# A change to a kernel

A Trainium2 kernel in raw Bass for eight cores. Each change is traced through the code before it is run; then its result is given, and at the end why.

## The inputs

From the reference program:

~~~python
kernel_name = 'mk_seq_postln_d1_jaxref_1024_2b0b7f'
~~~

The reference program's inputs, by name, type and shape, before any split over the cores:

~~~text
L0_attn_x: float32 [4, 4096, 1024]
L0_attn_W_in: float32 [1024, 3072]
L0_attn_b_in: float32 [3072]
L0_attn_k0: float32 [1, 1024, 128]
L0_attn_k1: float32 [1, 1024, 128]
L0_attn_gamma: float32 [1024]
L0_attn_beta: float32 [1024]
L0_attn_W_out: float32 [1024, 1024]
L0_attn_b_out: float32 [1024]
L0_ffn_norm1_w: float32 [1024]
L0_ffn_w1: float32 [4096, 1024]
L0_ffn_act_scale: float32 [1]
L0_ffn_act_bias: float32 [1]
L0_ffn_norm2_w: float32 [4096]
L0_ffn_w2: float32 [1024, 4096]
~~~

## The kernel

This version passes the check below. Parts that the changes do not touch are left out, as marked.

~~~python
import numpy as np
import ml_dtypes
import concourse.bass as bass
import concourse.mybir as mybir
from concourse.bass_utils import run_bass_kernel_spmd
F32 = mybir.dt.float32
BF16 = mybir.dt.bfloat16
F16 = mybir.dt.float16
F8 = mybir.dt.float8e4
OP = mybir.AluOpType
ACT = mybir.ActivationFunctionType
AX = mybir.AxisListType.X
BFnp = ml_dtypes.bfloat16
D = 1024
OPROJ = 3072
HID = 4096
KS = 128
TILE = 128
NHALO = 2
NT = 16
NALL = NHALO + NT
NWELEM = float(HID * D)
LEAD = 8
def _host_consts():
    t = np.arange(256)[:, None]
    f = np.arange(128)[None, :]
    turn = t * (f + 0.5)
    def wrap(p):
        p = np.mod(p, 256.0)
        p = np.where(p >= 128.0, p - 256.0, p)
        return np.where(p == -128.0, 0.0, p)
    cosp, sinp = wrap(turn + 64.0), wrap(turn + 128.0)
    blocks = [cosp[:128], sinp[:128], cosp[128:], sinp[128:],
              cosp[128:].T, sinp[128:].T, np.eye(128)]
    return {"phase": np.concatenate(blocks, axis=1).astype(BFnp)}
class Arena:
    def __init__(self, nc):
        self.nc = nc
        self.base = (nc.sbuf_base + 31) // 32 * 32
        self.total = nc.sbuf_top - self.base
        self.cur = 0
    def alloc(self, name, shape, dtype):
        per_part = int(np.prod(shape[1:])) * mybir.dt.size(dtype)
        off = (self.cur + 31) // 32 * 32
        self.cur = off + per_part
        assert self.cur <= self.total, \
            f"SBUF arena overflow at {name}: {self.cur} > {self.total}"
        return self.nc.alloc_sbuf_tensor_at(name, shape, dtype,
                                            offset=self.base + off)
def build_nc():
    nc = bass.Bass("TRN2", target_bir_lowering=False)
    def din(name, shape, dtype=F32):
        return nc.dram_tensor(name, shape, dtype, kind="ExternalInput").ap()
    x_own = din("x_own", [NT * TILE, D])
    x_halo = din("x_halo", [NHALO * TILE, D])
    hm = din("hm", [128, NHALO])
    W_in = din("W_in", [D, OPROJ])
    b_in = din("b_in", [1, OPROJ])
    kT_d = [din("k0_t", [KS, D]), din("k1_t", [KS, D])]
    gamma_t = din("gamma_t", [128, 8])
    beta_t = din("beta_t", [128, 8])
    W_out = din("W_out", [D, D])
    b_out = din("b_out", [1, D])
    nw1_r = din("nw1_r", [1, D])
    w1_t = din("w1_t", [D, HID])
    as_i = din("as_i", [1, 1])
    ab_i = din("ab_i", [1, 1])
    nw2_r = din("nw2_r", [1, HID])
    w2_t = din("w2_t", [HID, D])
    phase_d = din("c_phase", [128, 896], BF16)
    out_d = nc.dram_tensor("out", [NT * TILE, D], F32, kind="ExternalOutput").ap()
    sc_w2 = nc.dram_tensor("sc_w2", [128, 16 * D], F8, kind="Internal").ap()
    sc_nw2 = nc.dram_tensor("sc_nw2", [1, HID], BF16, kind="Internal").ap()
    sc_xp = nc.dram_tensor("sc_xp", [NT * TILE, D], BF16, kind="Internal").ap()
    ar = Arena(nc)
    A = ar.alloc
    ones_sq = A("ones_sq", [128, 128], F32)
    ones_row = A("ones_row", [1, 128], BF16)
    trig = A("trig", [128, 7 * 128], BF16)
    ident = A("ident", [128, 128], BF16)
    hm_s = A("hm_s", [128, NHALO], F32)
    gamma_s = A("gamma_s", [128, 8], F32)
    beta_s = A("beta_s", [128, 8], F32)
    cc = A("cc", [128, 4], F32)
    asab = A("asab", [128, 2], F32)
    wsum = [A(f"wsum{i}", [128, 32], F32) for i in range(2)]
    wq = [A(f"wq{i}", [128, 4], F32) for i in range(2)]
    ln = {p: A("ln" + p, [128, 5 * NALL], F32) for p in "12"}
    stat = A("stat", [128, 8 * NT], F32)
    ch = A("ch", [128, 8 * 2 * NT], F32)
    mv3 = A("mv3", [128, 8 * NT], F32)
    bnst = A("bnst", [128, 24], F32)
    ss2 = A("ss2", [128, 4 * NT], F32)
    am2 = A("am2", [128, 4 * NT], F32)
    ar.cur = (ar.cur + 31) // 32 * 32
    o_wq1 = ar.cur
    wq1 = A("wq1", [128, 8 * HID], F8)
    o_wg = ar.cur
    Wg = [A(f"Wg{g}", [128, 8 * D], BF16) for g in range(3)]
    o_wo = ar.cur
    Wo = A("Wo", [128, 8 * D], BF16)
    o_kt = ar.cur
    Ktab = [[A(f"K{k}{n}", [128, D], BF16) for n in "CI"] for k in range(2)]
    o_rows = ar.cur
    brow = [A(f"brow{g}", [128, D], BF16) for g in range(3)]
    bo = A("bo", [128, D], BF16)
    o_xr = ar.cur
    xr_own = [A(f"xr{i}", [128, D], F32) for i in range(6)]
    o_xn = ar.cur
    xn = [A(f"xn{i}", [128, D], BF16) for i in range(2)]
    v_own = [A(f"v{i}", [128, D], BF16) for i in range(3)]
    o_xnT = ar.cur
    xnT_own = [A(f"xnT{i}", [128, D], BF16) for i in range(4)]
    o_x1 = ar.cur
    x1_b = A("x1b", [128, D], BF16)
    y1 = [A(f"y1_{i}", [128, D], BF16) for i in range(3)]
    x2_b = A("x2b", [128, D], BF16)
    Pb = [A(f"Pb{i}", [128, D], BF16) for i in range(4)]
    y2 = A("y2", [128, D], BF16)
    y2T = A("y2T", [128, D], BF16)
    xpo = A("xpo", [128, D], BF16)
    lnj = A("lnj", [128, D], F8)
    kept_w = [A(f"kept{i}", [128, D], F8) for i in range(2)]
    o_stg = ar.cur
    stg = [A(f"stg{i}", [128, 1024], F32) for i in range(5)]
# ... lines 126 to 136 left out
    ar.cur = o_wg
    wq2a = A("wq2a", [128, 16 * D], F8)
    wq2b = A("wq2b", [128, 16 * D], F8)
    t2f = [A(f"t2f{i}", [128, D], F32) for i in range(4)]
    ar.cur = o_kt
# ... lines 142 to 146 left out
    xp_t = [None] + [A(f"xp{i}", [128, D], BF16) for i in (1, 2)]
    out_t = [A(f"outb{i}", [128, D], F32) for i in range(2)]
    t1 = A("t1", [128, D], F32)
    xq1 = A("xq1", [128, D], BF16)
    xp_t[0] = A("xp0", [128, D], BF16)
    xq1T = [A(f"xq1T{i}", [128, D], BF16) for i in range(2)]
    ar.cur = o_xn
    nw2r = A("nw2r", [128, HID], BF16)
    sqj = A("sqj", [128, D], BF16)
    ar.cur = o_xnT
    xq2T = [A(f"xq2T{i}", [128, D], BF16) for i in range(4)]
    ar.cur = o_x1
    q16 = [A(f"q16{i}", [128, D], F16) for i in range(2)]
    xq2o = [A(f"xq2o{i}", [128, D], BF16) for i in range(4)]
    def xr_b(j):
        return xr_head[j] if j < 3 else xr_own[(j - 3) % 6]
    def v_b(j):
        return v_head[j] if j < 5 else v_own[(j - 5) % 3]
    def xnT_b(j):
        return xnT_head[j] if j < 5 else xnT_own[(j - 5) % 4]
    from contextlib import ExitStack
    ctx = ExitStack()
    ps = [ctx.enter_context(nc.psum_tensor(f"ps{i}", [128, 1024], F32)) for i in range(4)]
    psT = [p.bitcast(BF16) for p in ps]
    def sem(name):
        return ctx.enter_context(nc.semaphore(name))
    def sems(name, n):
        return [sem(f"{name}{i}") for i in range(n)]
    from concourse.hw_specs import get_activation_tables
    sin_set = exp_set = None
    for _i, _funcs in enumerate(get_activation_tables(nc.m.arch).values()):
        fs = set(_funcs)
        if sin_set is None and ACT.Sin in fs:
            sin_set = _i
        if exp_set is None and {ACT.Identity, ACT.Square, ACT.Relu, ACT.Abs, ACT.Sign,
                                ACT.Ln, ACT.Exp}.issubset(fs):
            exp_set = _i
    MAGIC = 12582912.0
    eps5, eps8, nmagic = (cc[:, i:i + 1] for i in range(3))
    wf = {n: trig[:, i * 128:(i + 1) * 128]
          for i, n in enumerate(("f1a", "f2a", "f1b", "f2b", "i1", "i2", "ni1"))}
    def half(i, h):
        return ps[i][:, h * 512:(h + 1) * 512]
    xr_in = sems("xr_in", 9)
    phase_in, row_ld, small_in, kT_in = sem("phase_in"), sem("row_ld"), sem("small_in"), sems("kT_in", 2)
    win_in = sems("win_in", 3)
    wo_in = sem("wo_in")
    stg_in = sems("stg_in", 5)
    kept_out = sems("kept_out", 2)
    wq2b_in = sem("wq2b_in")
    ident_in, xpo_out = sem("ident_in"), sem("xpo_out")
    nw1_in, nw2_in, nw2_kept = sem("nw1_in"), sem("nw2_in"), sem("nw2_kept")
    xp_in = sems("xp_in", 3)
    out_done = sems("out_done", 2)
    row_mm, filt_mm, v_mm, x1_mm, x2_mm = (sem(n) for n in (
        "row_mm", "filt_mm", "v_mm", "x1_mm", "x2_mm"))
    f1_mm, i1_mm, f2_mm, i2_mm, o_mm, mean_mm, up_mm, down_mm = (sem(n) for n in (
        "f1_mm", "i1_mm", "f2_mm", "i2_mm", "o_mm", "mean_mm", "up_mm", "down_mm"))
    xn_turn, y2_turn, xq1_turn, xq2_turn = (sem(n) for n in (
        "xn_turn", "y2_turn", "xq1_turn", "xq2_turn"))
    cc_set, row_set, trig_set, k_set, v_raw, v_set = (sem(n) for n in (
        "cc_set", "row_set", "trig_set", "k_set", "v_raw", "v_set"))
    x1_set, x2_set, P1_set, P2_set, y1_set, y2_set, r_set = (sem(n) for n in (
        "x1_set", "x2_set", "P1_set", "P2_set", "y1_set", "y2_set", "r_set"))
    tot_set, scale_set, chain_set = (sem(n) for n in ("tot_set", "scale_set", "chain_set"))
    t1_set, am1_set, m1_set, q1_set, xq1_set = (sem(n) for n in (
        "t1_set", "am1_set", "m1_set", "q1_set", "xq1_set"))
    t2_set, am2_set, acc_set, m2_set, q2_set, xq2_set = (sem(n) for n in (
        "t2_set", "am2_set", "acc_set", "m2_set", "q2_set", "xq2_set"))
    add_set, bn_set, mv_set = (sem(n) for n in ("add_set", "bn_set", "mv_set"))
    xnh_set, xnTh_set = sem("xnh_set"), sem("xnTh_set")
    sin_done, st1_set, st2_set, job_done, w2a_done = (sem(n) for n in (
        "sin_done", "st1_set", "st2_set", "job_done", "w2a_done"))
    sq1_set, rs1_set, relu_set, relu2_set, sq2_set, rs2_set = (sem(n) for n in (
        "sq1_set", "rs1_set", "relu_set", "relu2_set", "sq2_set", "rs2_set"))
    xnT_set, y2T_set, xq1T_set, xq2T_set = (sem(n) for n in (
        "xnT_set", "y2T_set", "xq1T_set", "xq2T_set"))
    st3_set, on_set = sem("st3_set"), sem("on_set")
    ones_set, xn_set, xg_set, xadd_set, xpo_set, h_set = (sem(n) for n in (
        "ones_set", "xn_set", "xg_set", "xadd_set", "xpo_set", "h_set"))
    rounded, w2_rounded = (sem(n) for n in ("rounded", "w2_rounded"))
    NJ = 112
    def job(k):
        return ("sum", 0, k) if k < 32 else ("sum", 1, k - 32) if k < 64 else \
            ("round", 0, k - 64) if k < 96 else ("keep", 1, k - 80)
    def jobs_of(i):
        return (8 * (i - 3), 8 * (i - 2)) if i < 17 else (NJ, NJ)
    def kept(k):
        return kept_out[k % 2], 16 * ((k - 96) // 2 + 1)
    mean_step = {8: 0, 13: 1}
    def w_piece(w, n):
        if w == 0:
            c, dc = divmod(n, 8)
            return (w1_t[dc * 128:(dc + 1) * 128, c * 1024:(c + 1) * 1024],
                    wq1[:, dc * HID + c * 1024:dc * HID + (c + 1) * 1024])
        return (w2_t[n * 128:(n + 1) * 128, :],
                (wq2a, wq2b)[n // 16][:, (n % 16) * D:(n % 16 + 1) * D])
    def has_v(i):
        return LEAD - 1 <= i and i + 1 < NALL
    ring = [("filt", 0), ("filt", 1), ("t1", 0), ("filt", 2), ("filt", 3), ("t1", 1), ("row", 0),
            ("v", 0), ("t1", 2), ("v", 1), ("row", 1), ("t1", 3), ("v", 2), ("row", 2), ("t1", 4),
            ("v", 3), ("row", 3), ("t1", 5), ("v", 4), ("t1", 6), ("v", 5), ("t1", 7), ("v", 6),
            ("v", 7)]
    for i in range(1, NALL):
        ring += [("f1re", i), ("f1im", i), ("x1", i)]
        ring += [("t2", i - 2)] if i >= 4 else []
        ring += [("v", i + 1)] if has_v(i) else []
        ring += [("i1", i)]
        ring += [("f2re", i - 1), ("f2im", i - 1)] if i >= 3 else []
        ring += [("o", i - 2)] if i >= 4 else []
        ring += [("x2", i - 1)] if i >= 3 else []
        ring += [("mean", mean_step[i])] if i in mean_step else []
        ring += [("t1", i + 2)] if LEAD <= i + 2 < NALL else []
        ring += [("i2", i - 1)] if i >= 3 else []
    ring += [("f2re", 17), ("f2im", 17), ("t3", 0), ("x2", 17), ("t2", 16), ("up", 0), ("i2", 17),
             ("o", 16), ("up", 1), ("t2", 17), ("up", 2), ("t3", 1), ("up", 3), ("o", 17)]
    slot = {use: n % 4 for n, use in enumerate(ring)}
    ring_tail = {slot[use]: use for use in ring[-4:]}
    def read_out(kind, j):
        return {
            "row": (row_set, j + 1), "filt": (k_set, j + 1), "v": (v_raw, j + 1),
            "x1": (x1_set, j), "x2": (x2_set, j - 1),
            "f1re": (P1_set, 4 * j - 2), "f1im": (P1_set, 4 * j),
            "f2re": (P2_set, 4 * j - 6), "f2im": (P2_set, 4 * j - 4),
            "i1": (y1_set, j), "i2": (y2_set, j - 1), "o": (r_set, j - 1),
            "mean": (scale_set, 3 * j + 1), "up": (relu_set, j + 1),
            "t1": xnT_ready(j), "t2": (y2T_set, j - 1), "t3": (xq1T_set, j + 1),
        }[kind]
    def up_slot(t, c):
        return slot["up", c] if t == 0 else c % 2
    def down_slot(t):
        return 2 if t < NT - 1 else 0
    turns = []
    for _t in range(1, NT):
        turns += [(_t - 1, 0), (_t - 1, 1), (_t - 1, 2), (_t - 1, 3)]
        turns += [(_t + 1, None)] if _t + 1 < NT else []
    turns += [(NT - 1, c) for c in range(4)]
    def turn_half(t, c):
        return psT[3][:, D * (turns.index((t, c)) % 2):D * (turns.index((t, c)) % 2) + D]
    def xn_ready(j):
        return (xnh_set, j + 1) if j < LEAD else (xn_set, j - LEAD + 1)
    def xnT_ready(j):
        return (xnTh_set, j + 1) if j < LEAD else (xnT_set, j - LEAD + 1)
    def xr_landed(j):
        return (xr_in[6 + j], 16) if j < 3 else (xr_in[(j - 3) % 6], 16 * ((j - 3) // 6 + 1))
    def xp_landed(t):
        return xp_in[t % 3], 16 * (t // 3 + 1)
    def lncol(pre, j, k):
        return ln[pre][:, 5 * j + k:5 * j + k + 1]
    def col(buf, n, t, i):
        return buf[:, n * t + i:n * t + i + 1]
    def xsrc(j):
        return x_halo[j * TILE:(j + 1) * TILE, :] if j < NHALO else \
            x_own[(j - NHALO) * TILE:(j - NHALO + 1) * TILE, :]
    def tensor_program(e):
        def pair(kind, j):
            n = ring.index((kind, j))
            if n >= 4:
                e.wait_ge(*read_out(*ring[n - 4]))
            return slot[kind, j]
        def row(g):
            i = pair("row", g)
# ... lines 309 to 316 left out
        def filters(k):
            e.wait_ge(kT_in[k], 16)
            e.wait_ge(sin_done, 1)
            for n in range(2):
# ... lines 321 to 324 left out
                mm.then_inc(filt_mm, 1)
        def project(kind, j, g, done):
            i = pair(kind, j)
            for h in range(2):
                for c in range(8):
                    mm = e.matmul(half(i, h), xnT_b(j)[:, c * 128:(c + 1) * 128],
                                  Wg[g][:, c * D + h * 512:c * D + (h + 1) * 512],
                                  start=(c == 0), stop=(c == 7))
            mm.then_inc(done, 1)
        def turn(half_ps, src, done):
            for c in range(8):
                mm = e.transpose(half_ps[:, c * 128:(c + 1) * 128],
                                 src[:, c * 128:(c + 1) * 128], ident[:])
            mm.then_inc(done, 1)
        def turn_xn(j):
            i = pair("t1", j)
            if j == 0:
                e.wait_ge(ident_in, 16)
            e.wait_ge(*xn_ready(j))
            turn(psT[i][:, 0:D], xn[j % 2], xn_turn)
        def turn_y2(j):
            i = pair("t2", j)
            e.wait_ge(y2_set, j - 1)
            turn(psT[i][:, 0:D], y2, y2_turn)
        def turn_free(t, c):
            n = turns.index((t, c))
            if n < 2:
                e.wait_ge(*read_out(*ring_tail[3]))
            else:
                pt, pc = turns[n - 2]
                e.wait_ge(*((xq1T_set, pt + 1) if pc is None else (xq2T_set, 4 * pt + pc + 1)))
        def turn_xq1(t):
            if t < 2:
                half_ps = psT[pair("t3", t)][:, 0:D]
            else:
                half_ps = turn_half(t, None)
                turn_free(t, None)
            e.wait_ge(xq1_set, t + 1)
            turn(half_ps, xq1, xq1_turn)
        def turn_xq2(t, c):
            turn_free(t, c)
            e.wait_ge(xq2_set, 4 * t + c + 1)
            turn(turn_half(t, c), xq2o[c], xq2_turn)
        def proj_v(j):
            if j == 0:
                e.wait_ge(win_in[0], 128)
            e.wait_ge(xg_set, j + 1)
            project("v", j, 0, v_mm)
        def proj_x1(j):
            if j == 1:
                e.wait_ge(win_in[1], 128)
            project("x1", j, 1, x1_mm)
        def proj_x2(j):
            if j == NHALO:
                e.wait_ge(win_in[2], 128)
            project("x2", j, 2, x2_mm)
        def transform(re, im, j, prev, cur, done):
            for kind, a, b in ((re, "f1a", "f1b"), (im, "f2a", "f2b")):
                i = pair(kind, j)
                for h in range(2):
                    s = slice(h * 512, (h + 1) * 512)
                    e.matmul(half(i, h), wf[a], prev[:, s], start=True, stop=False)
                    mm = e.matmul(half(i, h), wf[b], cur[:, s], start=False, stop=True)
                mm.then_inc(done, 1)
        def forward1(j):
            if j == 1:
                e.wait_ge(trig_set, 3)
                e.wait_ge(v_set, 2)
            else:
                e.wait_ge(v_raw, j + 1)
            transform("f1re", "f1im", j, v_b(j - 1), v_b(j), f1_mm)
        def forward2(j):
            e.wait_ge(y1_set, j)
            transform("f2re", "f2im", j, y1[(j - 1) % 3], y1[j % 3], f2_mm)
        def inverse(kind, j, ready, n, done):
            i = pair(kind, j)
            for k, w in enumerate(("i1", "i2", "ni1", "i2")):
                e.wait_ge(ready, n + k + 1)
                for h in range(2):
                    s = slice(h * 512, (h + 1) * 512)
                    mm = e.matmul(half(i, h), wf[w], Pb[k][:, s], start=(k == 0),
                                  stop=(k == 3), skip_group_check=True)
            mm.then_inc(done, 1)
        def project_out(j):
            i = pair("o", j)
            if j == NHALO:
                e.wait_ge(wo_in, 128)
            e.wait_ge(y2T_set, j - 1)
            for h in range(2):
                for c in range(8):
                    mm = e.matmul(half(i, h), y2T[:, c * 128:(c + 1) * 128],
                                  Wo[:, c * D + h * 512:c * D + (h + 1) * 512],
                                  start=(c == 0), stop=(c == 7))
            mm.then_inc(o_mm, 1)
        def mean(w):
            i = pair("mean", w)
            e.wait_ge(tot_set, w + 1)
            e.matmul(ps[i][:, 0:1], ones_sq[:], wq[w][:, 0:1], start=True,
                     stop=True).then_inc(mean_mm, 1)
        def up(t, c):
            u = 4 * t + c
            if t == 0:
                i = pair("up", c)
            else:
                i = c % 2
                e.wait_ge(*(read_out(*ring_tail[i]) if u < 6 else (relu_set, u - 1)))
            if u == 0:
                e.wait_ge(job_done, NJ)
            if c == 0:
                e.wait_ge(xq1T_set, t + 1)
            for h in range(2):
                for dc in range(8):
                    o = dc * HID + c * 1024 + h * 512
                    mm = e.matmul(half(i, h), xq1T[t % 2][:, dc * 128:(dc + 1) * 128],
                                  wq1[:, o:o + 512], start=(dc == 0), stop=(dc == 7))
            mm.then_inc(up_mm, 1)
        def down(t, c):
            i = down_slot(t)
            if c == 0:
                if t == 0:
                    e.wait_ge(*read_out(*ring_tail[2]))
                elif t < NT - 1:
                    e.wait_ge(add_set, t)
                else:
                    e.wait_ge(relu_set, 4 * t + 3)
            if t == 0 and c < 2:
                e.wait_ge(w2a_done, 8 * (c + 1))
            elif t == 0 and c == 2:
                e.wait_ge(wq2b_in, 32)
            e.wait_ge(xq2T_set, 4 * t + c + 1)
            for h in range(2):
                for q in range(8):
                    n = c * 8 + q
                    o = (n % 16) * D + h * 512
                    mm = e.matmul(half(i, h), xq2T[c][:, q * 128:(q + 1) * 128],
                                  (wq2a, wq2b)[n // 16][:, o:o + 512],
                                  start=(c == 0 and q == 0), stop=(c == 3 and q == 7),
                                  skip_group_check=True)
            mm.then_inc(down_mm, 1)
        filters(0)
        turn_xn(0)
        filters(1)
        turn_xn(1)
        row(0)
        proj_v(0)
        turn_xn(2)
        proj_v(1)
        row(1)
        turn_xn(3)
        proj_v(2)
        row(2)
        turn_xn(4)
        proj_v(3)
        row(3)
        turn_xn(5)
        proj_v(4)
        turn_xn(6)
        proj_v(5)
        turn_xn(7)
        proj_v(6)
        proj_v(7)
        for i in range(1, NALL):
            forward1(i)
            proj_x1(i)
            if i >= 4:
                turn_y2(i - 2)
            if has_v(i):
                proj_v(i + 1)
            inverse("i1", i, P1_set, 4 * (i - 1), i1_mm)
            if i >= 3:
                forward2(i - 1)
            if i >= 4:
                project_out(i - 2)
            if i >= 3:
                proj_x2(i - 1)
            if i in mean_step:
                mean(mean_step[i])
            if LEAD <= i + 2 < NALL:
                turn_xn(i + 2)
            if i >= 3:
# ... lines 505 to 544 left out
    def vector_program(e):
        for i, val in enumerate((1e-5, 1e-8, -MAGIC)):
            e.memset(cc[:, i:i + 1], val).then_inc(cc_set, 1)
        def row(g):
            dst, scale = (brow[g], 1.0) if g < 3 else (bo, 0.5)
            e.tensor_scalar(dst[:], ps[slot["row", g]][:], scale, None, OP.mult)._wait_ge(
                row_mm, g + 1).then_inc(row_set, 1)
        def tables():
            e.tensor_scalar(trig[:, 0:512], sine[:, 0:512], 1.0, None, OP.mult)._wait_ge(
                sin_done, 1).then_inc(trig_set, 1)
            e.tensor_scalar(trig[:, 512:768], sine[:, 512:768], 1.0 / 128.0, None,
                            OP.mult).then_inc(trig_set, 1)
            e.tensor_scalar(trig[:, 768:896], sine[:, 512:640], -1.0 / 128.0, None,
                            OP.mult).then_inc(trig_set, 1)
        def filters(k):
            for n in range(2):
                e.tensor_scalar(Ktab[k][n][:], ps[slot["filt", 2 * k + n]][:], 1.0, None,
                                OP.mult)._wait_ge(filt_mm, 2 * k + n + 1).then_inc(k_set, 1)
        def normalise(j):
            if j >= 2:
                e.wait_ge(xn_turn, j - 1)
            e.tensor_scalar(xn[j % 2][:], xr_b(j)[:], lncol("1", j, 3), lncol("1", j, 4), OP.mult,
                            OP.add)._wait_ge(st1_set, 5 * (j + 1)).then_inc(xnh_set, 1)
        def take_xnT(j):
            if j == 0:
                e.wait_ge(small_in, 80)
            e.tensor_tensor(xnT_b(j)[:].rearrange("p (c r) -> p c r", c=8),
                            psT[slot["t1", j]][:, 0:D].rearrange("p (c r) -> p c r", c=8),
                            gamma_s[:].unsqueeze(2).to_broadcast([128, 8, 128]),
                            OP.mult)._wait_ge(xn_turn, j + 1).then_inc(xnTh_set, 1)
        def eval_v(j):
# ... lines 576 to 579 left out
            e.tensor_tensor(v_b(j)[:], ps[slot["v", j]][:], brow[0][:], OP.add)._wait_ge(
                v_mm, j + 1).then_inc(v_raw, 1)
            if j < NHALO:
                e.tensor_scalar(v_b(j)[:], v_b(j)[:], hm_s[:, j:j + 1], None, OP.mult)._wait_ge(
                    v_raw, j + 1).then_inc(v_set, 1)
        def eval_x1(j):
            if j >= 2:
                e.wait_ge(y1_set, j - 1)
            if j == 1:
                e.wait_ge(row_set, 4)
            e.tensor_tensor(x1_b[:], ps[slot["x1", j]][:], brow[1][:], OP.add)._wait_ge(
                x1_mm, j).then_inc(x1_set, 1)
        def eval_x2(j):
            if j >= 3:
                e.wait_ge(y2_set, j - 2)
            e.tensor_tensor(x2_b[:], ps[slot["x2", j]][:], brow[2][:], OP.add)._wait_ge(
                x2_mm, j - 1).then_inc(x2_set, 1)
        def take_y2T(j):
            if j > NHALO:
                e.wait_ge(o_mm, j - 2)
            e.tensor_scalar(y2T[:], psT[slot["t2", j]][:, 0:D], 1.0, None, OP.mult)._wait_ge(
                y2_turn, j - 1).then_inc(y2T_set, 1)
        def products(k, j):
            n, mm, done = ((j, f1_mm, P1_set), (j - 1, f2_mm, P2_set))[k]
            for m, (part, tab) in enumerate(((0, 0), (0, 1), (1, 1), (1, 0))):
                i = slot["f%d%s" % (k + 1, ("re", "im")[part]), j]
                e.tensor_tensor(Pb[m][:], ps[i][:], Ktab[k][tab][:], OP.mult)._wait_ge(
                    mm, 2 * n - 1 + part).then_inc(done, 1)
        def products1(j):
            if j == 1:
                e.wait_ge(k_set, 4)
            elif j < 4:
                e.wait_ge(i1_mm, j - 1)
            else:
                e.wait_ge(i2_mm, j - 3)
            products(0, j)
        def products2(j):
            if j < 17:
                e.wait_ge(i1_mm, j + 1)
            else:
                e.wait_ge(i2_mm, 15)
            products(1, j)
        def gate1(j):
            if j >= 4:
                e.wait_ge(f2_mm, 2 * (j - 3))
            e.wait_ge(x1_set, j)
            e.tensor_tensor(y1[j % 3][:], ps[slot["i1", j]][:], x1_b[:], OP.mult)._wait_ge(
                i1_mm, j).then_inc(y1_set, 1)
        def gate2(j):
            if j > NHALO:
                e.wait_ge(y2_turn, j - 2)
            e.wait_ge(x2_set, j - 1)
            e.tensor_tensor(y2[:], ps[slot["i2", j]][:], x2_b[:], OP.mult)._wait_ge(
                i2_mm, j - 1).then_inc(y2_set, 1)
        def residual(j):
            b = xr_b(j)
            e.wait_ge(xadd_set, j - 1)
            e.scalar_tensor_tensor(b[:], b[:], 2.0, ps[slot["o", j]][:], OP.mult,
                                   OP.add)._wait_ge(o_mm, j - 1).then_inc(r_set, 1)
        def mean_a(w):
            e.reduce_sum(wq[w][:, 0:1], wsum[w][:], axis=AX)._wait_ge(
                job_done, 32 * (w + 1)).then_inc(tot_set, 1)
        def mean_b(w):
            i = slot["mean", w]
            e.tensor_scalar(wq[w][:, 2:3], ps[i][:, 0:1], 1.0 / NWELEM, 1e-5, OP.mult,
                            OP.max)._wait_ge(mean_mm, w + 1).then_inc(scale_set, 1)
            e.reciprocal(wq[w][:, 1:2], wq[w][:, 2:3])._wait_ge(
                scale_set, 3 * w + 1).then_inc(scale_set, 1)
            e.tensor_scalar(wq[w][:, 3:4], wq[w][:, 2:3], -1.0, None,
                            OP.mult).then_inc(scale_set, 1)
        n16 = [0]
        chain_n = [0]
        def round_to(dst, src, m_col, ready, k, qs, ds):
            q = q16[n16[0] % 2]
            n16[0] += 1
            e.tensor_scalar(q[:], src, m_col, 1536.0, OP.mult, OP.add)._wait_ge(
                ready, k).then_inc(qs[0], 1)
            e.tensor_scalar(dst[:], q[:], -1536.0, None, OP.add)._wait_ge(*qs).then_inc(ds, 1)
# ... lines 658 to 667 left out
        def quant1(t):
            am = col(stat, 8, t, 1)
            if t == 0:
                e.wait_ge(nw1_in, 16)
                e.wait_ge(xpo_set, 12)
            e.tensor_tensor(t1[:], xp_t[t % 3][:], nw1r[:], OP.mult)._wait_ge(
                *xp_landed(t)).then_inc(t1_set, 1)
            e.reduce_max(am, t1[:], axis=AX, apply_absolute_value=True)._wait_ge(
                t1_set, t + 1).then_inc(am1_set, 1)
            e.wait_ge(am1_set, t + 1)
            scale_chain(t, 0, am, 0, rs1_set, m1_set)
            if t >= 1:
                e.wait_ge(xq1_turn, t)
            round_to(xq1, t1[:], col(ch, 8, 2 * t, 4), chain_set, chain_n[0],
                     (q1_set, t + 1), xq1_set)
        def eval_up(t, c):
            u = 4 * t + c
            if u == 0:
                e.wait_ge(nw2_in, 16)
            e.tensor_tensor(t2f[c][:], t2f[c][:], nw2r[:, c * 1024:(c + 1) * 1024],
                            OP.mult)._wait_ge(sq2_set, u + 1).then_inc(t2_set, 1)
            e.reduce_max(col(am2, 4, t, c), t2f[c][:], axis=AX, apply_absolute_value=True)._wait_ge(
                t2_set, u + 1).then_inc(am2_set, 1)
        def quant2(t):
            ss, am = col(stat, 8, t, 2), col(stat, 8, t, 3)
            e.reduce_sum(ss, ss2[:, 4 * t:4 * t + 4], axis=AX)._wait_ge(
                sq2_set, 4 * t + 4).then_inc(acc_set, 1)
            e.reduce_max(am, am2[:, 4 * t:4 * t + 4], axis=AX)._wait_ge(
                am2_set, 4 * t + 4).then_inc(acc_set, 1)
            e.wait_ge(acc_set, 2 * t + 2)
            scale_chain(t, 1, am, 1, rs2_set, m2_set)
        m_ready = [0]
        def round2(t, c):
            u = 4 * t + c
            if c == 0:
                m_ready[0] = chain_n[0]
            if t >= 1:
                e.wait_ge(xq2_turn, u - 3)
            round_to(xq2o[c], t2f[c][:], col(ch, 8, 2 * t + 1, 4), chain_set, m_ready[0],
                     (q2_set, u + 1), xq2_set)
# ... lines 708 to 755 left out
        eval_v(7)
        for i in range(1, NALL):
            products1(i)
            eval_x1(i)
# ... lines 760 to 808 left out
    def scalar_program(e):
        def table(sid):
            e.add_instruction(mybir.InstLoadActFuncSet(
                name=nc.get_next_instruction_name(), act_func_set_id=sid, ins=[], outs=[]))
# ... lines 813 to 823 left out
        def ln1(j):
            e.wait_ge(*xr_landed(j))
            ln_stats("1", j, j, xr_b(j), st1_set)
        def ln2(j):
            e.wait_ge(r_set, j - 1)
            ln_stats("2", j, j - 2, xr_b(j), st2_set)
        def take_xnT(j):
            if j >= 9:
                e.wait_ge(x2_mm, j - 5)
            e.activation(xnT_b(j)[:], psT[slot["t1", j]][:, 0:D], ACT.Identity)._wait_ge(
                xn_turn, j + 1).then_inc(xnT_set, 1)
        def take_xq1T(t):
            if t == 0:
                e.wait_ge(xpo_set, 13)
            if t >= 2:
                e.wait_ge(up_mm, 4 * (t - 1))
            src = psT[slot["t3", t]][:, 0:D] if t < 2 else turn_half(t, None)
            e.activation(xq1T[t % 2][:], src, ACT.Identity)._wait_ge(
                xq1_turn, t + 1).then_inc(xq1T_set, 1)
        def take_xq2T(t, c):
            if t >= 1:
                e.wait_ge(down_mm, 4 * (t - 1) + c + 1)
            e.activation(xq2T[c][:], turn_half(t, c), ACT.Identity)._wait_ge(
                xq2_turn, 4 * t + c + 1).then_inc(xq2T_set, 1)
        def work(first, end):
            for k in range(first, end):
                kind, w, n = job(k)
                b = stg[k % 5]
                if kind == "sum":
                    e.activation(b[:], b[:], ACT.Abs, accum_out=wsum[w][:, n:n + 1])._wait_ge(
                        stg_in[k % 5], 16 * (k // 5 + 1)).then_inc(job_done, 1)
                else:
                    if kind == "round" and n == 0:
                        e.wait_ge(x2_mm, 4)
                        e.wait_ge(xpo_set, 1)
                    if k >= 98:
                        e.wait_ge(*kept(k - 2))
                    dst = w_piece(w, n)[1] if kind == "round" else kept_w[k % 2][:]
                    e.activation(dst, b[:], ACT.Sign, bias=nmagic,
                                 saturate=False)._wait_ge(rounded, k - 63).then_inc(job_done, 1)
        def w2_sign(n):
            if n == 0:
                e.wait_ge(v_mm, NALL)
            e.activation(w_piece(1, n)[1], stg[(NJ + n) % 5][:], ACT.Sign, bias=nmagic,
                         saturate=False)._wait_ge(w2_rounded, n + 1).then_inc(w2a_done, 1)
        def quant1(t):
            lnv, rs = (col(ch, 8, 2 * t, i) for i in (0, 1))
            if t == 0:
                e.wait_ge(x1_set, 17)
            else:
                e.wait_ge(sq1_set, t)
            e.activation(xpsq[:], xp_t[t % 3][:], ACT.Square, accum_out=col(stat, 8, t, 0))._wait_ge(
                *xp_landed(t)).then_inc(sq1_set, 1)
            e.activation(lnv, col(stat, 8, t, 0), ACT.Ln, scale=1.0 / D, bias=eps8)._wait_ge(
                sq1_set, t + 1).then_inc(rs1_set, 1)
            e.activation(rs, lnv, ACT.Exp, scale=-0.5)._wait_ge(
                rs1_set, 2 * t + 1).then_inc(rs1_set, 1)
        def relu(t, c):
            u = 4 * t + c
            if c == 0:
                e.wait_ge(m1_set, t + 1)
            if u == 0:
                e.wait_ge(P1_set, 68)
            if u == 1:
                e.wait_ge(P2_set, 64)
            if u >= 2:
                e.wait_ge(h_set, u - 1)
            e.activation(r1s[c % 2][:], ps[up_slot(t, c)][:], ACT.Relu,
                         scale=col(ch, 8, 2 * t, 5))._wait_ge(up_mm, u + 1).then_inc(relu_set, 1)
        def square(t, c):
            u = 4 * t + c
            r = r1s[c % 2]
            e.activation(r[:], r[:], ACT.Square)._wait_ge(relu_set, u + 1).then_inc(relu2_set, 1)
        def power(t, c):
            u = 4 * t + c
            e.wait_ge(*((sq2_set, u) if u else (f1_mm, 34)))
            e.activation(sqj[:], t2f[c][:], ACT.Square, accum_out=col(ss2, 4, t, c))._wait_ge(
                h_set, u + 1).then_inc(sq2_set, 1)
        def quant2(t):
            lnv, rs = (col(ch, 8, 2 * t + 1, i) for i in (0, 1))
            e.activation(lnv, col(stat, 8, t, 2), ACT.Ln, scale=1.0 / HID, bias=eps8)._wait_ge(
                acc_set, 2 * t + 1).then_inc(rs2_set, 1)
            e.activation(rs, lnv, ACT.Exp, scale=-0.5)._wait_ge(
                rs2_set, 2 * t + 1).then_inc(rs2_set, 1)
        def norm(t):
            var, nmu, lnv, rs, nmr = (col(mv3, 8, t, i) for i in range(1, 6))
            o = out_t[t % 2]
            e.activation(lnv, var, ACT.Ln, bias=eps5)._wait_ge(mv_set, 2 * t + 1).then_inc(
                st3_set, 1)
            e.activation(rs, lnv, ACT.Exp, scale=-0.5)._wait_ge(st3_set, 3 * t + 1).then_inc(
                st3_set, 1)
            e.wait_ge(mv_set, 2 * t + 2)
            e.activation(nmr, nmu, ACT.Identity, scale=rs)._wait_ge(st3_set, 3 * t + 2).then_inc(
                st3_set, 1)
            e.activation(o[:], o[:], ACT.Identity, bias=nmr, scale=rs)._wait_ge(
                st3_set, 3 * t + 3).then_inc(on_set, 1)
        e.dma_start(out=ident[:], in_=phase_d[:, 768:896]).then_inc(ident_in, 16)
        e.dma_start(out=gamma_s[:], in_=gamma_t).then_inc(small_in, 16)
        e.dma_start(out=beta_s[:], in_=beta_t).then_inc(small_in, 16)
        e.dma_start(out=hm_s[:], in_=hm).then_inc(small_in, 16)
        e.dma_start(out=asab[:, 0:1], in_=as_i[0, :].partition_broadcast(128)).then_inc(small_in, 16)
        e.dma_start(out=asab[:, 1:2], in_=ab_i[0, :].partition_broadcast(128)).then_inc(small_in, 16)
        table(sin_set)
        e.activation(sine[:], phase[:], ACT.Sin, scale=float(np.float32(2.0 * np.pi / 256.0)))._wait_ge(
            phase_in, 16).then_inc(sin_done, 1)
        table(exp_set)
        e.wait_ge(cc_set, 3)
        for j in range(LEAD):
            ln1(j)
        for i in range(3, NALL):
            first, end = jobs_of(i)
            if i >= 5:
                ln2(i - 3)
            if i == 17:
                quant1(0)
                for n in range(3):
                    w2_sign(n)
            mid = (first + end) // 2
            work(first, mid)
            if LEAD <= i + 2 < NALL:
                ln1(i + 2)
            work(mid, end)
            if LEAD <= i + 2 < NALL:
                take_xnT(i + 2)
        take_xq1T(0)
        ln2(15)
        for n in range(3, 6):
            w2_sign(n)
        ln2(16)
        quant1(1)
        w2_sign(6)
        w2_sign(7)
        relu(0, 0)
        square(0, 0)
        w2_sign(8)
        power(0, 0)
        relu(0, 1)
        square(0, 1)
        w2_sign(9)
        w2_sign(10)
        power(0, 1)
        take_xq1T(1)
        relu(0, 2)
        square(0, 2)
        w2_sign(11)
        w2_sign(12)
        power(0, 2)
        ln2(17)
        relu(0, 3)
        square(0, 3)
        w2_sign(13)
        power(0, 3)
        w2_sign(14)
        w2_sign(15)
        for t in range(1, NT):
            quant2(t - 1)
            relu(t, 0)
            square(t, 0)
            relu(t, 1)
            power(t, 0)
            square(t, 1)
            take_xq2T(t - 1, 0)
            take_xq2T(t - 1, 1)
            power(t, 1)
            relu(t, 2)
            square(t, 2)
            if t >= 2:
                norm(t - 2)
            power(t, 2)
            take_xq2T(t - 1, 2)
            if t + 1 < NT:
                quant1(t + 1)
            relu(t, 3)
            square(t, 3)
            take_xq2T(t - 1, 3)
            if t + 1 < NT:
                take_xq1T(t + 1)
            power(t, 3)
        quant2(NT - 1)
        take_xq2T(NT - 1, 0)
        take_xq2T(NT - 1, 1)
        norm(NT - 2)
        take_xq2T(NT - 1, 2)
        take_xq2T(NT - 1, 3)
        norm(NT - 1)
    def gpsimd_program(e):
        for g in range(3):
            for c in range(8):
                e.dma_start(out=Wg[g][:, c * D:(c + 1) * D],
                            in_=W_in[c * 128:(c + 1) * 128, g * D:(g + 1) * D]).then_inc(
                    win_in[g], 16)
            if g == 0:
                e.dma_start(out=row_in[:], in_=b_in).then_inc(row_ld, 16)
                e.dma_start(out=orow_in[:], in_=b_out).then_inc(row_ld, 16)
                e.memset(ones_row[:], 1.0).then_inc(ones_set, 1)
                e.memset(ones_sq[:], 1.0).then_inc(ones_set, 1)
        def normalise1(j):
            e.wait_ge(xn_turn, j - 1)
            e.tensor_scalar(xn[j % 2][:], xr_b(j)[:], lncol("1", j, 3), lncol("1", j, 4), OP.mult,
                            OP.add)._wait_ge(st1_set, 5 * (j + 1)).then_inc(xn_set, 1)
        def normalise2(j):
            if j > NHALO:
                e.wait_ge(xpo_out, 16 * (j - 2))
            e.tensor_scalar(xpo[:], xr_b(j)[:], lncol("2", j, 3), lncol("2", j, 4), OP.mult,
                            OP.add)._wait_ge(st2_set, 5 * (j - 1)).then_inc(xpo_set, 1)
        def beta_head(j):
            if j == 0:
                e.wait_ge(small_in, 80)
            s = xnT_b(j)[:].rearrange("p (c r) -> p c r", c=8)
            e.tensor_tensor(s, s, beta_s[:].unsqueeze(2).to_broadcast([128, 8, 128]),
                            OP.add)._wait_ge(*xnT_ready(j)).then_inc(xg_set, 1)
        def gamma_beta(j):
            e.wait_ge(*xnT_ready(j))
            for c in range(8):
                s = xnT_b(j)[:, c * 128:(c + 1) * 128]
                op = e.tensor_scalar(s, s, gamma_s[:, c:c + 1], beta_s[:, c:c + 1], OP.mult, OP.add)
            op.then_inc(xg_set, 1)
        def xadd(j):
            if j == NHALO:
                e.wait_ge(row_set, 4)
            b = xr_b(j)
            e.tensor_tensor(b[:], b[:], bo[:], OP.add)._wait_ge(*xn_ready(j)).then_inc(xadd_set, 1)
        def work(first, end):
            for k in range(first, end):
                kind, w, n = job(k)
                b = stg[k % 5]
                if kind != "sum":
                    if n in (0, 16):
                        e.wait_ge(scale_set, 3 * w + 3)
                    e.tensor_scalar(b[:], b[:], wq[w][:, 1:2], MAGIC, OP.mult, OP.add)._wait_ge(
                        stg_in[k % 5], 16 * (k // 5 + 1)).then_inc(rounded, 1)
        def affine(t, c):
            u = 4 * t + c
            if t >= 1:
                e.wait_ge(q2_set, u - 3)
            else:
                e.wait_ge(x2_mm, 16)
            e.tensor_scalar(t2f[c][:], r1s[c % 2][:], asab[:, 0:1], asab[:, 1:2], OP.mult,
                            OP.add)._wait_ge(relu2_set, u + 1).then_inc(h_set, 1)
        def w2_round(n):
            k = NJ + n
            b = stg[k % 5]
            if n == 0:
                e.wait_ge(scale_set, 6)
            e.wait_ge(stg_in[k % 5], 16 * (k // 5 + 1))
            e.tensor_scalar(b[:], b[:], wq[1][:, 1:2], MAGIC, OP.mult, OP.add).then_inc(
                w2_rounded, 1)
        e.dma_start(out=sc_nw2, in_=nw2_r).then_inc(nw2_kept, 16)
        for j in range(LEAD):
            beta_head(j)
        e.wait_ge(filt_mm, 4)
        for c in range(8):
            e.dma_start(out=Wo[:, c * D:(c + 1) * D],
                        in_=W_out[c * 128:(c + 1) * 128, :]).then_inc(wo_in, 16)
        for j in range(NHALO, 6):
            xadd(j)
        for i in range(3, NALL):
            first, end = jobs_of(i)
            mid = (first + end) // 2
            if i == 17:
                e.wait_ge(v_raw, NALL)
                e.dma_start(out=nw1r[:], in_=nw1_r[0, :].partition_broadcast(128)).then_inc(nw1_in, 16)
                for n in range(5):
                    w2_round(n)
            work(first, mid)
            if LEAD <= i + 1 < NALL:
                gamma_beta(i + 1)
            if i >= 5:
                normalise2(i - 3)
            work(mid, end)
            if i + 3 >= 6 and i + 3 <= LEAD - 1:
                xadd(i + 3)
            if LEAD <= i + 2 < NALL:
                normalise1(i + 2)
                xadd(i + 2)
        w2_round(5)
        normalise2(15)
        w2_round(6)
        w2_round(7)
        normalise2(16)
        w2_round(8)
        affine(0, 0)
        w2_round(9)
        w2_round(10)
        affine(0, 1)
        w2_round(11)
        w2_round(12)
        affine(0, 2)
        normalise2(17)
        w2_round(13)
        affine(0, 3)
        w2_round(14)
        w2_round(15)
        for t in range(1, NT):
            for c in range(4):
                affine(t, c)
    def sync_program(e):
        def xload(j):
            if j >= 9:
                e.wait_ge(xpo_set, j - 7)
            e.dma_start(out=xr_b(j)[:], in_=xsrc(j)).then_inc(xr_landed(j)[0], 16)
        def xp_store(j):
            e.wait_ge(xpo_set, j - 1)
            e.dma_start(out=sc_xp[(j - NHALO) * TILE:(j - NHALO + 1) * TILE, :],
                        in_=xpo[:]).then_inc(xpo_out, 16)
        def kT_load(k):
            e.dma_start(out=kT[k][:], in_=kT_d[k]).then_inc(kT_in[k], 16)
        def xp_load(t):
            if t == 0:
                e.wait_ge(xpo_set, 12)
            elif t < 3:
                e.wait_ge(xpo_set, 14)
            else:
                e.wait_ge(add_set, t - 2)
            e.wait_ge(xpo_out, 16 * min(t + 1, NT))
            e.dma_start(out=xp_t[t % 3][:],
                        in_=sc_xp[t * TILE:(t + 1) * TILE, :]).then_inc(xp_in[t % 3], 16)
        def load(k):
            w, n = job(k)[1:] if k < NJ else (1, k - NJ)
            e.dma_start(out=stg[k % 5][:], in_=w_piece(w, n)[0]).then_inc(stg_in[k % 5], 16)
        def work(first, end):
            for k in range(first, end):
                e.wait_ge(job_done, k + 1)
                if k >= 96:
                    e.dma_start(out=sc_w2[:, (k - 96) * D:(k - 95) * D],
                                in_=kept_w[k % 2][:]).then_inc(kept_out[k % 2], 16)
                load(k + 5)
        def wq2b_load(h):
            if h == 0:
                e.wait_ge(x1_mm, NALL - 1)
                e.wait_ge(*kept(NJ - 2))
                e.wait_ge(*kept(NJ - 1))
            e.dma_start(out=wq2b[:, 8 * h * D:8 * (h + 1) * D],
                        in_=sc_w2[:, 8 * h * D:8 * (h + 1) * D]).then_inc(wq2b_in, 16)
        def w2_next(first, end):
            for n in range(first, end):
                e.wait_ge(w2a_done, n + 1)
                load(NJ + n + 5)
        def store(t):
            e.wait_ge(on_set, t + 1)
            e.dma_start(out=out_d[t * TILE:(t + 1) * TILE, :], in_=out_t[t % 2][:]).then_inc(
                out_done[t % 2], 16)
        e.dma_start(out=phase[:], in_=phase_d[:, 0:768]).then_inc(phase_in, 16)
        xload(0)
        kT_load(0)
        kT_load(1)
        xload(1)
        xload(2)
        e.wait_ge(win_in[0], 128)
        for j in range(3, 9):
            xload(j)
        e.wait_ge(row_mm, 4)
        e.wait_ge(filt_mm, 4)
        for k in range(5):
            load(k)
        for i in range(3, NALL):
            first, end = jobs_of(i)
            mid = (first + end) // 2
            work(first, mid)
            if 9 <= i + 3 < NALL:
                xload(i + 3)
            if i >= 5:
                xp_store(i - 3)
            if i == 16:
                xp_load(0)
            work(mid, end)
        e.wait_ge(f1_mm, 34)
        e.wait_ge(nw2_kept, 16)
        e.dma_start(out=nw2r[:], in_=sc_nw2[0, :].partition_broadcast(128)).then_inc(nw2_in, 16)
        w2_next(0, 3)
        xp_load(1)
        w2_next(3, 6)
        xp_store(15)
        w2_next(6, 9)
        xp_store(16)
        w2_next(9, 11)
        wq2b_load(0)
        wq2b_load(1)
        xp_store(17)
        for t in range(1, NT):
            if t + 1 < NT:
                xp_load(t + 1)
            if t >= 2:
                store(t - 2)
        store(NT - 2)
        store(NT - 1)
        e.wait_ge(out_done[0], 16 * NT // 2)
        e.wait_ge(out_done[1], 16 * NT // 2)
    with nc.Block() as block:
        @block.sync
        def _(e):
            sync_program(e)
        @block.tensor
        def _(e):
            tensor_program(e)
        @block.vector
        def _(e):
            vector_program(e)
        @block.scalar
        def _(e):
            scalar_program(e)
        @block.gpsimd
        def _(e):
            gpsimd_program(e)
    ctx.close()
    return nc
def kernel(L0_attn_x, L0_attn_W_in, L0_attn_b_in, L0_attn_k0, L0_attn_k1,
           L0_attn_gamma, L0_attn_beta, L0_attn_W_out, L0_attn_b_out,
           L0_ffn_norm1_w, L0_ffn_w1, L0_ffn_act_scale, L0_ffn_act_bias,
           L0_ffn_norm2_w, L0_ffn_w2):
    x = np.ascontiguousarray(np.asarray(L0_attn_x, dtype=np.float32))
    B, T, _ = x.shape
    consts = _host_consts()
    nc = build_nc()
    shared = {
        "W_in": np.ascontiguousarray(np.asarray(L0_attn_W_in, np.float32)),
        "b_in": np.ascontiguousarray(np.asarray(L0_attn_b_in, np.float32)).reshape(1, OPROJ),
        "k0_t": np.ascontiguousarray(np.asarray(L0_attn_k0, np.float32).reshape(D, KS).T),
        "k1_t": np.ascontiguousarray(np.asarray(L0_attn_k1, np.float32).reshape(D, KS).T),
        "gamma_t": np.ascontiguousarray(
            np.asarray(L0_attn_gamma, np.float32).reshape(8, 128).T),
        "beta_t": np.ascontiguousarray(
            np.asarray(L0_attn_beta, np.float32).reshape(8, 128).T),
        "W_out": np.ascontiguousarray(np.asarray(L0_attn_W_out, np.float32)),
        "b_out": np.ascontiguousarray(np.asarray(L0_attn_b_out, np.float32)).reshape(1, D),
        "nw1_r": np.ascontiguousarray(np.asarray(L0_ffn_norm1_w, np.float32)).reshape(1, D),
        "w1_t": np.ascontiguousarray(np.asarray(L0_ffn_w1, np.float32).T),
# ... lines 1251 to 1274 left out
    for core in range(8):
        b, h = core // 2, core % 2
        s = h * (NT * TILE)
        out[b, s:s + NT * TILE] = res.results[core]["out"]
    return out
~~~

## The check

Each version is built for the chip and then run in the instruction-level simulator with its race detector on. The run must end, and the outputs must be finite and agree with the reference within bounds. A version can fail by a data race, a semaphore race, a deadlock, NaN or inf, wrong values, a read of memory that it has not written, or a refusal by the build. The simulator fills memory that was never written with NaN and refuses most reads of bytes that still belong to an earlier tile.

## Change 1, to the kernel above

~~~diff
--- before.py
+++ after.py
@@ -69,7 +69,7 @@
     w2_t = din("w2_t", [HID, D])
     phase_d = din("c_phase", [128, 896], BF16)
     out_d = nc.dram_tensor("out", [NT * TILE, D], F32, kind="ExternalOutput").ap()
-    sc_w2 = nc.dram_tensor("sc_w2", [128, 16 * D], F8, kind="Internal").ap()
+    sc_w2 = nc.dram_tensor("sc_w2", [128, 24 * D], F8, kind="Internal").ap()
     sc_nw2 = nc.dram_tensor("sc_nw2", [1, HID], BF16, kind="Internal").ap()
     sc_xp = nc.dram_tensor("sc_xp", [NT * TILE, D], BF16, kind="Internal").ap()
     ar = Arena(nc)
@@ -193,7 +193,7 @@
     wo_in = sem("wo_in")
     stg_in = sems("stg_in", 5)
     kept_out = sems("kept_out", 2)
-    wq2b_in = sem("wq2b_in")
+    kept_in = sems("kept_in", 3)
     ident_in, xpo_out = sem("ident_in"), sem("xpo_out")
     nw1_in, nw2_in, nw2_kept = sem("nw1_in"), sem("nw2_in"), sem("nw2_kept")
     xp_in = sems("xp_in", 3)
@@ -225,12 +225,12 @@
     ones_set, xn_set, xg_set, xadd_set, xpo_set, h_set = (sem(n) for n in (
         "ones_set", "xn_set", "xg_set", "xadd_set", "xpo_set", "h_set"))
     rounded, w2_rounded = (sem(n) for n in ("rounded", "w2_rounded"))
-    NJ = 112
+    NJ = 120
     def job(k):
         return ("sum", 0, k) if k < 32 else ("sum", 1, k - 32) if k < 64 else \
-            ("round", 0, k - 64) if k < 96 else ("keep", 1, k - 80)
+            ("round", 0, k - 64) if k < 96 else ("keep", 1, k - 88)
     def jobs_of(i):
-        return (8 * (i - 3), 8 * (i - 2)) if i < 17 else (NJ, NJ)
+        return tuple(NJ * (m - 3) // 14 for m in (i, i + 1)) if i < 17 else (NJ, NJ)
     def kept(k):
         return kept_out[k % 2], 16 * ((k - 96) // 2 + 1)
     mean_step = {8: 0, 13: 1}
@@ -447,10 +447,10 @@
                     e.wait_ge(add_set, t)
                 else:
                     e.wait_ge(relu_set, 4 * t + 3)
-            if t == 0 and c < 2:
-                e.wait_ge(w2a_done, 8 * (c + 1))
-            elif t == 0 and c == 2:
-                e.wait_ge(wq2b_in, 32)
+            if t == 0 and c == 0:
+                e.wait_ge(w2a_done, 8)
+            elif t == 0:
+                e.wait_ge(kept_in[c - 1], 16)
             e.wait_ge(xq2T_set, 4 * t + c + 1)
             for h in range(2):
                 for q in range(8):
@@ -947,34 +947,26 @@
                 take_xnT(i + 2)
         take_xq1T(0)
         ln2(15)
-        for n in range(3, 6):
+        for n in range(3, 5):
             w2_sign(n)
         ln2(16)
         quant1(1)
-        w2_sign(6)
-        w2_sign(7)
+        for n in range(5, 8):
+            w2_sign(n)
         relu(0, 0)
         square(0, 0)
-        w2_sign(8)
         power(0, 0)
         relu(0, 1)
         square(0, 1)
-        w2_sign(9)
-        w2_sign(10)
         power(0, 1)
         take_xq1T(1)
         relu(0, 2)
         square(0, 2)
-        w2_sign(11)
-        w2_sign(12)
         power(0, 2)
         ln2(17)
         relu(0, 3)
         square(0, 3)
-        w2_sign(13)
         power(0, 3)
-        w2_sign(14)
-        w2_sign(15)
         for t in range(1, NT):
             quant2(t - 1)
             relu(t, 0)
@@ -1101,19 +1093,11 @@
         w2_round(6)
         w2_round(7)
         normalise2(16)
-        w2_round(8)
         affine(0, 0)
-        w2_round(9)
-        w2_round(10)
         affine(0, 1)
-        w2_round(11)
-        w2_round(12)
         affine(0, 2)
         normalise2(17)
-        w2_round(13)
         affine(0, 3)
-        w2_round(14)
-        w2_round(15)
         for t in range(1, NT):
             for c in range(4):
                 affine(t, c)
@@ -1148,13 +1132,15 @@
                     e.dma_start(out=sc_w2[:, (k - 96) * D:(k - 95) * D],
                                 in_=kept_w[k % 2][:]).then_inc(kept_out[k % 2], 16)
                 load(k + 5)
-        def wq2b_load(h):
-            if h == 0:
-                e.wait_ge(x1_mm, NALL - 1)
+        def kept_load(q):
+            if q == 0:
+                e.wait_ge(v_mm, NALL)
                 e.wait_ge(*kept(NJ - 2))
                 e.wait_ge(*kept(NJ - 1))
-            e.dma_start(out=wq2b[:, 8 * h * D:8 * (h + 1) * D],
-                        in_=sc_w2[:, 8 * h * D:8 * (h + 1) * D]).then_inc(wq2b_in, 16)
+            if q == 1:
+                e.wait_ge(x1_mm, NALL - 1)
+            place = (wq2a[:, 8 * D:16 * D], wq2b[:, 0:8 * D], wq2b[:, 8 * D:16 * D])[q]
+            e.dma_start(out=place, in_=sc_w2[:, 8 * q * D:8 * (q + 1) * D]).then_inc(kept_in[q], 16)
         def w2_next(first, end):
             for n in range(first, end):
                 e.wait_ge(w2a_done, n + 1)
@@ -1192,13 +1178,11 @@
         e.dma_start(out=nw2r[:], in_=sc_nw2[0, :].partition_broadcast(128)).then_inc(nw2_in, 16)
         w2_next(0, 3)
         xp_load(1)
-        w2_next(3, 6)
+        kept_load(0)
+        kept_load(1)
+        kept_load(2)
         xp_store(15)
-        w2_next(6, 9)
         xp_store(16)
-        w2_next(9, 11)
-        wq2b_load(0)
-        wq2b_load(1)
         xp_store(17)
         for t in range(1, NT):
             if t + 1 < NT:
~~~

### Trace

1. The hunks, in order.
- `sc_w2` grows from 16·D to 24·D columns of F8 in DRAM.
- The semaphore `wq2b_in` becomes three, `kept_in[0..2]`.
- `NJ` goes from 112 to 120. The keep job's piece is now `k - 88`, and `jobs_of` splits 120 jobs over 14 steps.
- `down` at t=0 waits `w2a_done` 8 for c=0, and `kept_in[c - 1]` for c=1..3.
- Scalar drops `w2_sign(8..15)` and regroups 3..7.
- GpSimd drops `w2_round(8..15)`.
- `wq2b_load` becomes `kept_load(q)`, which fills the upper half of `wq2a` and both halves of `wq2b`.
- Sync calls the three loads after `xp_load(1)` and drops `w2_next(3, 11)`.

2. `sc_w2` indices. Keep jobs run k=96..119, so n = 8..31. The store writes columns (k-96)·D to (k-95)·D: k=96 writes 0..D, k=119 writes 23D..24D, which fits 24·D. `kept_load(0)` reads blocks 0..7 (n=8..15), `kept_load(1)` reads n=16..23, `kept_load(2)` reads n=24..31. `down` reads `(wq2a, wq2b)[n // 16]` at `(n % 16) * D`: n=8 is column 8D of `wq2a`, n=16 column 0 of `wq2b`, n=31 column 15D of `wq2b`. All three places agree.

3. Are all keep stores landed before the loads? `kept(118)` is `kept_out[0]` at 16·12 = 192, and `kept(119)` is `kept_out[1]` at 192. Each parity has twelve jobs, so these are full totals. The Trainium skill's DMA page states that only the full completion count means all data has landed; a full total leaves no later DMA to fill it. Both waits sit in q=0, ahead of all three loads on the same sequencer. This closes.

4. May the destinations be overwritten? `wq2a` is 16·1024 one-byte elements, 16 KiB, at `o_wg`. `Wg[0]` is 8·1024 two-byte elements, 16 KiB, so `wq2a` covers exactly `Wg[0]` and `wq2b` covers `Wg[1]`. `Wg[0]` is read by `v`, and `e.wait_ge(v_mm, NALL)` covers it. `Wg[1]` is read by `x1`, and `e.wait_ge(x1_mm, NALL - 1)` precedes q=1. `w2_sign(0..7)` writes columns 0..8D only, disjoint from q=0.

5. Staging count. Sync's `work` ends at k=119 with `load(124)`, which is w2 piece 4. `w2_next(0, 3)` loads `NJ+5`, `NJ+6`, `NJ+7`: pieces 5, 6, 7. GpSimd rounds 0..4, 5, 6, 7 and Scalar signs 0..7. Piece 0 uses stage 120%5 = 0 and waits 16·25; the loads into stage 0 up to k=120 number 25. `w2a_done` reaches 8, which c=0 of `down` awaits.

6. Job spans. `jobs_of(3)` is 0..8, `jobs_of(10)` is 60..68, `jobs_of(13)` is 85..94 (mid 89), `jobs_of(14)` is 94..102 (mid 98), `jobs_of(15)` is 102..111 and `jobs_of(16)` is 111..120. They are contiguous and end at 120. Sum jobs for weight 1 end at k=63 in step 10, before the mean in step 13. Round job 64 now falls in step 10 and still waits `x2_mm` 4 and `xpo_set` 1 on Scalar.

7. Could the moved sync waits lock? `kept_load(1)` waits for `x1_mm` 17 ahead of `xp_store(15)`. Sync has already passed `f1_mm` 34, and Tensor issues `proj_x1(17)` right after `forward1(17)`. Its ring predecessor's read happens on Vector in the same region, and nothing printed makes it depend on `xpo_out` of 15. No cycle appears.

8. The GpSimd `work` body was not edited, but the keep numbering it tests was:
`if n in (0, 16): e.wait_ge(scale_set, 3 * w + 3)`.
For k=64 (n=0, w=0) and k=80 (n=16, w=0) the wait is 3. In the old numbering k=96 gave n=16, w=1, so the first use of `wq[1]` waited for 6. In the new numbering k=96 gives n=8, w=1: neither 0 nor 16. The next match is k=104, n=16. So k=96..103 execute
`e.tensor_scalar(b[:], b[:], wq[w][:, 1:2], MAGIC, OP.mult, OP.add)`
with w=1 and no wait on `scale_set` beyond 3.

9. Who writes `wq[1][:, 1:2]`? `mean_b(1)` on Vector: `e.reciprocal(wq[w][:, 1:2], wq[w][:, 2:3])`, which brings `scale_set` to 5, after `mean_mm` reaches 2. Tensor issues `mean(1)` in step 13, after `proj_x2(12)`. The position of `mean_b(1)` in Vector's loop is left out, but it cannot run before that matmul.

10. Does some other path order k=96 after it? GpSimd reaches k=96 as its third job of step 14, before `gamma_beta(15)`. Its own wait is `stg_in[1]` at 16·20, for `load(96)`, which sync issues after `job_done` 92. Scalar's job 91 is in step 13, after `ln2(10)` and `ln1(15)` and before `take_xnT(15)`. `ln2(10)` waits `r_set` 9, which is `residual(10)`, whose `o_mm` 9 comes from Tensor's step 12. `ln1(15)` waits for an x load held by `xpo_set` 8. Rounds 85..95 wait only on staging and `rounded`.

11. The rest of GpSimd's past: `gamma_beta(14)` needs the turn of tile 14, made in Tensor step 12; `normalise1(15)` needs `xn_turn` 14, the turn of tile 13 in step 11; `normalise2(10)` goes back to `residual(10)`. The earliest signal that follows `mean(1)` in Tensor order is `turn_xn(15)`, and GpSimd first sees it in `gamma_beta(15)`, after k=97. Even that would order against the matmul, not against the reciprocal on another engine. The Trainium skill's overview page says unsynchronised concurrent access between engines is a hazard, and here no semaphore chain stands between writer and reader.

12. The effect. No printed line writes column 1 of `wq[1]` earlier, so an early read would take unwritten bytes; a late one takes the right scale. On either timing the read at k=96 and the reciprocal are unordered, and the detector looks for exactly that pair. The wait at k=104 guards only later jobs.

13. Weighing. Addresses, counts, kept-store waits and overlays close. The missing `scale_set` 6 wait for k=96..103 holds on every schedule as an unordered pair; NaN or an unwritten read depends on whether GpSimd outruns Vector. The forecast is a data race on `wq[1][:, 1:2]` between GpSimd's `tensor_scalar` and Vector's `reciprocal`.

Verdict before the run: it fails with a data race (chance of passing: 5 in 100).

### Result

The version read memory that it had not written, or went out of bounds.

~~~text
RuntimeError: Attempt to read data for sbuf tensor wq1_55 (id: 18) accessed memory that's uninitialized
~~~

## Trying a fix

Step 8 found it. The message's `wq1_55` is most likely `wq[1]`, the small scale tile, since `up` waits for all jobs before reading the large `wq1`. The repair waits for `scale_set` 6 at job 96; testing `k` ties that to the first keep job.

~~~diff
--- before.py
+++ after.py
@@ -1041,5 +1041,5 @@
                 b = stg[k % 5]
                 if kind != "sum":
-                    if n in (0, 16):
+                    if k in (64, 96):
                         e.wait_ge(scale_set, 3 * w + 3)
                     e.tensor_scalar(b[:], b[:], wq[w][:, 1:2], MAGIC, OP.mult, OP.add)._wait_ge(
~~~

Job 64 waits for `scale_set` 3 and job 96 for 6, so both reciprocals precede their first reads on GpSimd. The new risk is a lock, as job 96 now stands in step 14. Ring entry `f1im` 14 already needs `mean` 1 read out, and tile work up to there needs only GpSimd's step 13, so no cycle appears. The left-out Vector schedule keeps a small doubt, as does a fault hidden behind the first. Chance of passing: 90 in 100.

The patched version passed the check.

The pass confirms that a wait for `scale_set` 6 at job 96 cures the fault; the patched version was not run on a chip. Job 64 still waits for 3, and the dropped repeat at job 80 was redundant on the same queue. Nothing of the change is given up. That no lock would arise rested partly on Vector's left-out schedule, as the forecast granted, and the run bears it out.

## Why change 1 failed

The rule comes from the Trainium skill's overview: engines run in parallel and synchronise only through semaphores, so a reader on another engine must be ordered after the write, by a wait that reaches the writer's count or by a chain of waits that leads back to it. Before the change the first keep job had n=16, so the test on `n` placed the wait for 6 at that job, and jobs 97 to 111 followed it on GpSimd's queue.

A chip would be exposed to the same fault: w2 pieces n=8 to 15 could be rounded with whatever the column held (not run).

The trace in hindsight. Steps 8 to 11 found the lost wait and the unordered pair; the error is the forecast in step 13. Step 12 rightly names both timings but leaves them open, and step 13 chooses a race without asking which access comes first.

The trace's own facts lean one way. Before k=96 the latest Tensor results named in steps 10 and 11 come from Tensor's step 12: the turn of tile 14 for `gamma_beta(14)`, and `o_mm` 9 behind `ln2(10)`. `mean(1)` stands in Tensor's step 13, and `mean_b(1)` waits for `mean_mm` 2 after it. The read can therefore start ahead of the write by about a step.

Step 12 also states that no printed line writes that column earlier. A read ahead of a column's only writer is an unwritten read, so that outcome should have ranked above the data race. The patched version changes only the test that places this wait, and its pass bears the cause out.

To carry over. When job numbering changes, re-evaluate every unedited test on the piece index, such as `n in (0, 16)`, at the first job of each kind. If a lost wait guarded the first write of a buffer, compare how far upstream reader and writer stand before choosing between a race and an unwritten read.
